# A change to a kernel

A Trainium2 kernel in raw Bass. Each change is traced through the code before it is run; then its result is given, and at the end why.

## The inputs

The reference program's inputs, by name, type and shape:

~~~text
x: float32 [128, 128, 128]
adj: float32 [128, 128, 128]
L0_gnn_W: float32 [128, 128]
L0_gnn_b: float32 [128]
L0_ffn_Wr: float32 [128, 8]
L0_ffn_br: float32 [8]
L0_ffn_ln_g: float32 [8, 128]
L0_ffn_ln_b: float32 [8, 128]
L0_ffn_W1: float32 [8, 128, 512]
L0_ffn_b1: float32 [8, 512]
L0_ffn_W2: float32 [8, 512, 128]
L0_ffn_b2: float32 [8, 128]
~~~

## The kernel

This version passes the check below. Parts that the changes do not touch are left out, as marked.

~~~python
from contextlib import ExitStack
import concourse.bass as bass
from concourse import mybir
F32, F16, BF16 = mybir.dt.float32, mybir.dt.float16, mybir.dt.bfloat16
I32, U32 = mybir.dt.int32, mybir.dt.uint32
ALU = mybir.AluOpType
ACT = mybir.ActivationFunctionType
AX = mybir.AxisListType
P = 128
EPS = 1e-5
TINY = 1.2e-38
WSCALE = 64.0
GPU = 4
WB = 16
RING_A, RING_B = 6, 4
def ge(eng, sem, count, most=None):
    if isinstance(count, int) and most is not None:
        count = min(count, most)
    if not isinstance(count, int) or count > 0:
        eng.wait_ge(sem, count)
class Time:
    def __init__(self, ring, i, k, active):
        self.ring, self.i, self.k, self.active = ring, i, k, active
    def unit(self, stage):
        m, r = self.i + (self.k - stage) // self.ring, (self.k - stage) % self.ring
        return self.ring * m + r, m, r
def steps(eng, ring, units, last_stage, step, start_round=None, after_first=None):
    def one(i, k, active):
        if k == 0 and start_round:
            start_round(i)
        step(Time(ring, i, k, active))
    def peeled(t):
        one(t // ring, t % ring, [0 <= t - s < units for s in range(last_stage + 1)])
    for t in range(2 * ring):
        peeled(t)
        if t == ring - 1 and after_first:
            after_first()
    with eng.Fori(2, units // ring) as i:
        for k in range(ring):
            one(i, k, [True] * (last_stage + 1))
    for t in range(units // ring * ring, units + last_stage):
        peeled(t)
class Offsets:
    def __init__(self, eng, name, table, most):
        self.eng, self.table, self.most = eng, table, most
        self.regs = [eng.alloc_register(f"{name}_offset{n}") for n in range(2 * (RING_B + 1))]
    def load(self, i):
        at = self.table[:, :, :].rearrange("o t n -> o (t n)")
        self.eng.load(self.regs, at[0:1, bass.ds(2 * RING_B * i, 2 * (RING_B + 1))])
        self.values = [self.eng.snap(reg, min_val=0, max_val=self.most) for reg in self.regs]
    def of(self, t, stage, n):
        return self.values[2 * (t.k - stage + RING_B) + n]
def pick(ap, u):
    return ap[bass.ds(u, 1)].rearrange("o n c d -> (o n) c d")
def gnn_moe(nc, x, adj, gnn_w, gnn_b, wr, br, ln_g, ln_b, w1, b1, w2, b2, out):
    B, N, D = x.shape
    E, _, H = w1.shape
    HJ = H // P
    TOKENS = B * N
    UNITS = B // GPU
    UW = GPU * P
    PAIRS = E * (E - 1) // 2
    SUBS = 2
    TW = SUBS * P
    TILES = (TOKENS + PAIRS * (TW - 1)) // TW
    TILES += -TILES % RING_B
    LISTS = TILES * SUBS
    ROW = 2 * D + 2
    PAD_ROW = TOKENS
    ROUNDS = B // WB
    BIAS = 2 * HJ
    assert N == P and D == P and B == P and H % TW == 0
    rows = nc.dram_tensor("token_rows", [TOKENS + 1, ROW], F32).ap()
    x_u = x.rearrange("(u c) n d -> u n c d", c=GPU)
    adj_u = adj.rearrange("(u c) n m -> u n c m", c=GPU)
    rows_u = rows[0:TOKENS, :].rearrange("(u c n) f -> u n c f", c=GPU, n=P)
    rows_c = rows[0:TOKENS, :].rearrange("(c n) f -> n c f", n=P)
    out_rows = out.rearrange("b n d -> (b n) d")
    with ExitStack() as ctx:
        def sb(name, shape, dt=F32, where=ctx):
            return where.enter_context(nc.sbuf_tensor(name, shape, dt))
        def sem(name):
            return ctx.enter_context(nc.semaphore(name))
        ident = sb("ident", [P, P])
        before = sb("before", [P, P], BF16)
# ... lines 86 to 109 left out
        keep = sb("keep", [P, PAIRS, B], BF16)
        iota_t = sb("iota_t", [1, TILES])
        a_ends = sb("a_ends", [1, E - 1])
        list_f = sb("list_f", [P, LISTS])
        logits = sb("logits", [P, B, E])
        list_i = sb("list_i", [P, LISTS], I32)
        pe_at = sb("pe_at", [1, TILES + 3 * RING_B, 2], I32)
        act_at = sb("act_at", [1, TILES + 3 * RING_B, 2], I32)
        with ExitStack() as a:
            x_in = sb("x_in", [P, RING_A, GPU, P], where=a)
            adj_in = sb("adj_in", [P, RING_A, GPU, P], where=a)
            pair_rows = sb("pair_rows", [P, RING_A, GPU, 2 * D], where=a)
            adjT = sb("adjT", [P, 3, UW], where=a)
            xd = sb("xd", [P, 2, GPU, P], where=a)
# ... lines 124 to 133 left out
            y = sb("y", [P, 2, 4 * GPU], where=a)
            dinv = sb("dinv", [P, RING_A, GPU], where=a)
            xs = sb("xs", [P, 2, GPU], where=a)
            nms = sb("nms", [P, 2, GPU], where=a)
            rt = sb("rt", [P, 2, GPU], where=a)
            ratio = sb("ratio", [P, RING_A, GPU], where=a)
        wab = sb("wab", [P, B, 2])
        wide = [sb(f"r_wide{n}", [P, B, E]) for n in range(2)]
# ... lines 142 to 155 left out
        list_t = sb("list_t", [P, LISTS])
        tq = sb("tq", [1, TILES, PAIRS], BF16)
        q_of = sb("q_of", [1, TILES])
        ta = sb("ta", [1, TILES])
        tb = sb("tb", [1, TILES])
        tile_row = sb("tile_row", [P, RING_B, SUBS, ROW])
        get_idx = sb("get_idx", [P, RING_B, SUBS], I32)
        put_idx = sb("put_idx", [P, RING_B, SUBS], I32)
        xh = sb("xh", [P, 2, TW], F16)
        xl = sb("xl", [P, 2, TW], F16)
        hid = sb("hid", [P, 2, HJ, TW])
        hid_h = sb("hid_h", [P, 2, 2, HJ, TW], F16)
        hid_l = sb("hid_l", [P, 2, 2, HJ, TW], F16)
        yT = sb("yT", [P, 2, 2, TW])
        part = sb("part", [P, 2, SUBS, D])
        result = sb("result", [P, RING_B, SUBS, D])
        bank = [ctx.enter_context(nc.psum_tensor(f"bank{n}", [P, 512], F32)) for n in range(8)]
        x_ld = [sem(f"x_ld{r}") for r in range(RING_A)]
        adj_ld = [sem(f"adj_ld{r}") for r in range(RING_A)]
        rows_st = [sem(f"rows_st{r}") for r in range(RING_A)]
        small_ld, w1_ld, w2_ld = sem("small_ld"), sem("w1_ld"), sem("w2_ld")
        pad_st, wab_st = sem("pad_st"), sem("wab_st")
        filled, consts = sem("filled"), sem("consts")
        prep_ps, prep_ok = sem("prep_ps"), sem("prep_ok")
        (stats_ok, mv_ok, ve_ok, z_ok, y_ok, dinv_ok, xs1_ok, xs_ok, xd_ok, adjT_ps, adjT_ok, agg_ps,
         agg_ok, dsum_ps, dsum_ok, gnn_ps, relu_ok, x1_ok, xn_ok, rt_ok, ratio_ok, xnT_ps,
         xnT_ok, lg_ps, lg_ok) = (sem("a_" + n) for n in (
             "stats", "mv", "ve", "z", "y", "dinv", "xs1", "xs", "xd", "adjT_ps", "adjT", "agg_ps", "agg",
             "dsum_ps", "dsum", "gnn_ps", "relu", "x1", "xn", "rt", "ratio", "xnT_ps", "xnT",
             "lg_ps", "lg"))
        link, gap_ok, exp_ok, wab_ok, count_ok, prefix_ps = (sem("r_" + n) for n in (
            "link", "gap", "exp", "wab", "count", "prefix_ps"))
        hot_ok, acc_ps, acc_used, list_sum, list_ok, table_ok, shift_ps = (sem("r_" + n) for n in (
            "hot", "acc_ps", "acc_used", "list_sum", "list", "table", "shift_ps"))
        scaled_ok, high_ok, low_ok = sem("w_scaled"), sem("w_high"), sem("w_low")
        row_ld = [sem(f"row_ld{r}") for r in range(RING_B)]
        (get_idx_ok, put_idx_ok, xT_ps, xh_ok, xl_ok, z_ps, hid_ok, hh_ok, hl_ok, y_ps, yT_ok, back_ps,
         part_ok, res_ok, out_st) = (sem("b_" + n) for n in (
             "get_idx", "put_idx", "xT_ps", "xh", "xl", "z_ps", "hid", "hh", "hl", "y_ps", "yT",
             "back_ps", "part", "res", "out_st"))
        STAT2 = 5
        STEPS_A = UNITS + STAT2
        SMALL = 8
        FILLS, CONSTS = 5, 15
        block = ctx.enter_context(nc.Block())
        def rows_left(eng):
            for r in range(RING_A):
                eng.wait_ge(rows_st[r], 16 * ((UNITS - r + RING_A - 1) // RING_A))
        @block.sync
        def _(sp):
            def small(dst, src):
                sp.dma_start(dst, src).then_inc(small_ld, 16)
            small(gnn_w_in[:, :], gnn_w)
            small(gnn_b_row[:, :], gnn_b.rearrange("(a d) -> a d", a=1))
            small(wr_sb[:, :], wr)
            small(ln_in[0:E, :], ln_g)
            small(ln_in[E:2 * E, :], ln_b)
            small(b1_in[:, :], b1.rearrange("e (j p) -> (e j) p", p=P))
            small(b2_in[:, :], b2)
            small(br_all[:, :], br.partition_broadcast(P))
            def step(t):
                if t.active[0]:
                    u, m, r = t.unit(0)
                    ge(sp, x1_ok, u - RING_A + 1)
                    sp.dma_start(x_in[:, r], pick(x_u, u)).then_inc(x_ld[r], 16)
                    ge(sp, z_ok, u - RING_A + 1)
                    ge(sp, adjT_ps, u - RING_A + 1)
                    sp.dma_start(adj_in[:, r], pick(adj_u, u)).then_inc(adj_ld[r], 16)
                if t.active[7]:
                    u, m, r = t.unit(7)
                    ge(sp, xn_ok, u + 1)
                    sp.dma_start(pick(rows_u, u)[:, :, 0:2 * D], pair_rows[:, r]).then_inc(rows_st[r], 16)
            def experts_weights():
                sp.dma_start(w1_f[:, :, :], w1.rearrange("e p h -> p e h")).then_inc(w1_ld, 16)
                sp.dma_start(w2_f[:, :, :].rearrange("p e (j d) -> p (e j) d", j=HJ),
                             w2.rearrange("e (j p) d -> p (e j) d", p=P)).then_inc(w2_ld, 16)
            steps(sp, RING_A, UNITS, 7, step, after_first=experts_weights)
            sp.wait_ge(consts, CONSTS)
            sp.dma_start(rows[TOKENS:TOKENS + 1, :], zero_row[:, :]).then_inc(pad_st, 16)
            sp.wait_ge(wab_ok, 1)
            sp.dma_start(rows_c[:, :, 2 * D:2 * D + 2], wab[:, :, :]).then_inc(wab_st, 16)
            sp.wait_ge(pad_st, 16)
            sp.wait_ge(wab_st, 16)
            rows_left(sp)
            sp.wait_ge(out_st, 16 * SUBS * TILES)
        @block.gpsimd
        def _(pool):
            def fill(ap, value):
                pool.memset(ap, value).then_inc(filled, 1)
            def const(ins):
                ins.then_inc(consts, 1)
            fill(ident[:, :], 0.0)
            fill(before[:, :], 1.0)
            fill(keep[:, :, :], 1.0)
            fill(ones_b[:, :], 1.0)
            fill(neg_half[:, :], -0.5)
            pool.wait_ge(filled, FILLS)
# ... lines 253 to 256 left out
            const(pool.affine_select(out=keep[:, :, :], in_=keep[:, :, :], compare_op=ALU.is_gt, fill=0.0,
                                     base=0, pattern=[[0, PAIRS], [1, B]], channel_multiplier=0))
            for ap, pattern, base, per_row in ((iota_e, [[1, E]], -E, 0), (iota_q, [[1, PAIRS]], 0, 0),
                                               (iota_lo, [[1, P]], 0, 0), (iota_hi, [[1, LISTS]], 0, 0),
                                               (number, [[P, WB]], 1, 1),
                                               (round_base, [[WB * P, ROUNDS]], 0, 0),
                                               (iota_t, [[1, TILES]], 0, 0)):
                const(pool.iota(ap[:, :], pattern=pattern, base=base, channel_multiplier=per_row,
                                allow_small_or_imprecise_dtypes=True))
            const(pool.memset(zero_row[:, :], 0.0))
# ... lines 267 to 272 left out
            const(last)
            def step(t):
                if t.active[4]:
                    u, m, r = t.unit(4)
                    ge(pool, relu_ok, u + 1)
                    ge(pool, rows_st[r], 16 * m)
                    pool.tensor_tensor(pair_rows[:, r, :, D:2 * D], x_in[:, r], relu[:, r % 2],
                                       ALU.add).then_inc(x1_ok, 1)
                if t.active[0] or t.active[STAT2]:
                    u, m, r = t.unit(0)
                    ge(pool, z_ok, u + 1)
                    ge(pool, xs_ok, u - 1, UNITS)
                    ge(pool, xn_ok, u - STAT2 - 1)
                    ge(pool, ratio_ok, u - STAT2 - 1)
                    pool.tensor_tensor(y[:, r % 2], z[:, r % 2], neg_half[:, :], ALU.pow).then_inc(y_ok, 1)
            steps(pool, RING_A, UNITS, STAT2, step)
            for n, split in enumerate((w1_s, w2_s)):
                pool.wait_ge(high_ok, n + 1)
                pool.tensor_tensor(split[:, :, 1, :], w_s[:, :, :], split[:, :, 0, :],
                                   ALU.subtract).then_inc(low_ok, 1)
            pool.wait_ge(list_ok, 1)
            pool.wait_ge(wab_st, 16)
            pool.wait_ge(pad_st, 16)
            rows_left(pool)
            last_row, last_token = pool.to_reg(TOKENS), pool.to_reg(TOKENS - 1)
            def scatter(u, r, sub):
                pool.indirect_dma_start(
                    out_rows, bass.IndirectOffsetOnAxis(ap=put_idx[:, r, sub:sub + 1].bitcast(U32), axis=0),
                    result[:, r, sub, :], None,
                    bounds_check=last_token, oob_is_err=False).then_inc(out_st, 16)
            def step_b(t):
                if t.active[6]:
                    u6, _, r6 = t.unit(6)
                    ge(pool, out_st, 16 * SUBS * u6)
                    ge(pool, res_ok, u6 + 1)
                    ge(pool, put_idx_ok, u6 + 1)
                if t.active[1]:
                    u1, _, r1 = t.unit(1)
                    ge(pool, get_idx_ok, u1 + 1)
                    ge(pool, res_ok, u1 - RING_B + 1)
                if t.active[5]:
                    u, m, r = t.unit(5)
                    pool.tensor_copy(put_idx[:, r, :], list_i[:, bass.ds(SUBS * u, SUBS)]).then_inc(put_idx_ok, 1)
                if t.active[6]:
                    scatter(u6, r6, 0)
                if t.active[1]:
                    for sub in range(SUBS):
                        pool.indirect_dma_start(
                            tile_row[:, r1, sub, :], None, rows[:, :],
                            bass.IndirectOffsetOnAxis(ap=get_idx[:, r1, sub:sub + 1].bitcast(U32), axis=0),
                            bounds_check=last_row, oob_is_err=False).then_inc(row_ld[r1], 16)
                if t.active[0]:
                    u, m, r = t.unit(0)
                    ge(pool, row_ld[r], 16 * SUBS * m)
                    pool.tensor_copy(get_idx[:, r, :], list_i[:, bass.ds(SUBS * u, SUBS)]).then_inc(get_idx_ok, 1)
                if t.active[6]:
                    scatter(u6, r6, 1)
            steps(pool, RING_B, TILES, 6, step_b)
        @block.scalar
        def _(act):
            def step(t):
                if t.active[2]:
                    u, m, r = t.unit(2)
                    ge(act, xs_ok, u + 1)
                    ge(act, agg_ps, u - 1)
                    for c in range(GPU):
                        last = act.activation(xd[:, r % 2, c], x_in[:, r, c], ACT.Identity,
                                              bias=nms[:, r % 2, c:c + 1], scale=xs[:, r % 2, c:c + 1])
                    last.then_inc(xd_ok, 1)
                if t.active[0]:
                    u, m, r = t.unit(0)
                    ge(act, adjT_ps, u + 1)
                    ge(act, agg_ps, u - 2)
                    ge(act, dsum_ps, u - 2)
                    act.activation(adjT[:, r % 3], bank[r % 2][:, :], ACT.Copy).then_inc(adjT_ok, 1)
                if t.active[3]:
                    u, m, r = t.unit(3)
                    ge(act, gnn_ps, u + 1)
                    ge(act, x1_ok, u - 1)
                    for c in range(GPU):
                        last = act.activation(relu[:, r % 2, c], bank[4 + r % 2][:, c * P:(c + 1) * P],
                                              ACT.Relu, scale=dinv[:, r, c:c + 1])
                    last.then_inc(relu_ok, 1)
                if t.active[2]:
                    u, m, r = t.unit(2)
                    ge(act, agg_ps, u + 1)
                    ge(act, gnn_ps, u - 1)
                    act.activation(aggT[:, r % 2], bank[2][:, :], ACT.Copy).then_inc(agg_ok, 1)
                    ge(act, dsum_ps, u + 1)
                    act.activation(degsum[:, r % 2], bank[3][0:1, :], ACT.Copy).then_inc(dsum_ok, 1)
                if t.active[7]:
                    u, m, r = t.unit(7)
                    ge(act, xnT_ps, u + 1)
                    ge(act, lg_ps, u - 1)
                    act.activation(xnT[:, r % 2], bank[6][:, :], ACT.Copy).then_inc(xnT_ok, 1)
            act.wait_ge(prep_ok, 3)
            steps(act, RING_A, UNITS, 7, step)
            act.wait_ge(w1_ld, 16)
            for e in range(E):
# ... lines 372 to 376 left out
            act.activation(sm["e"][:, :], sm["t1"][:, :], ACT.Exp).then_inc(exp_ok, 1)
            act.wait_ge(low_ok, 1)
            act.wait_ge(w2_ld, 16)
            act.activation(w_s[:, :, :], w2_f[:, :, :], ACT.Copy, scale=WSCALE).then_inc(scaled_ok, 1)
            act.wait_ge(scaled_ok, 2)
            act.activation(w2_s[:, :, 0, :], w_s[:, :, :], ACT.Copy).then_inc(high_ok, 1)
            act.wait_ge(table_ok, 1)
            bias_of = biases[:, :, :].rearrange("p e n -> p (e n)")
            act_offset = Offsets(act, "act", act_at, BIAS * (E - 1))
            def expert(t, n):
                if t.active[3]:
                    u, m, r = t.unit(3)
                    e = act_offset.of(t, 3, n)
                    ge(act, hl_ok, 2 * u + n - 1)
                    for j in range(HJ):
                        if j % 2 == 0:
                            ge(act, z_ps, 4 * u + (2 * n + j // 2 + 1))
                        last = act.activation(hid[:, n, j], bank[2 * n + j // 2][:, j % 2 * TW:(j % 2 + 1) * TW],
                                              ACT.Gelu, bias=bias_of[:, bass.ds(e + j, 1)], scale=1.0 / WSCALE)
                    last.then_inc(hid_ok, 1)
                if t.active[4]:
                    u, m, r = t.unit(4)
                    e = act_offset.of(t, 4, n)
                    ge(act, y_ps, 2 * u + n + 1)
                    ge(act, back_ps, u - 1)
                    act.activation(yT[:, r % 2, n], bank[5 + n][:, 0:TW], ACT.Identity,
                                   bias=bias_of[:, bass.ds(e + HJ, 1)], scale=1.0 / WSCALE).then_inc(yT_ok, 1)
            def step_b(t):
                expert(t, 0)
                if t.active[2]:
                    u, m, r = t.unit(2)
                    ge(act, xT_ps, u + 1)
                    ge(act, z_ps, 4 * u - 4)
                    act.activation(xh[:, r % 2], bank[4][:, 0:TW], ACT.Copy).then_inc(xh_ok, 1)
                expert(t, 1)
            steps(act, RING_B, TILES, 4, step_b, start_round=act_offset.load)
        @block.tensor
        def _(pe):
# ... lines 415 to 420 left out
            pe.wait_ge(prep_ok, 3)
            def step(t):
                if t.active[0]:
                    u, m, r = t.unit(0)
                    ge(pe, adj_ld[r], 16 * m + 16)
                    ge(pe, adjT_ok, u - 1)
                    for c in range(GPU):
                        last = pe.transpose(bank[r % 2][:, c * P:(c + 1) * P], adj_in[:, r, c], ident[:, :])
                    last.then_inc(adjT_ps, 1)
                if t.active[3]:
                    u, m, r = t.unit(3)
                    ge(pe, agg_ok, u + 1)
                    ge(pe, dsum_ok, u + 1)
                    ge(pe, relu_ok, u - 1)
                if t.active[8]:
                    u8, _, r8 = t.unit(8)
                    ge(pe, xnT_ok, u8 + 1)
                    ge(pe, lg_ok, u8)
                for c in range(GPU):
                    cols = slice(c * P, (c + 1) * P)
                    if t.active[3]:
                        o = bank[4 + r % 2][:, cols]
                        pe.matmul(o, aggT[:, r % 2, cols], gnn_wT[:, :], start=True, stop=False)
                        last = pe.matmul(o, degsum[:, r % 2, cols], gnn_b_row[:, :], start=False, stop=True)
                        if c == GPU - 1:
                            last.then_inc(gnn_ps, 1)
                    if t.active[8]:
                        last = pe.matmul(bank[7][:, c * E:(c + 1) * E], xnT[:, r8 % 2, cols], wr_sb[:, :],
                                         start=True, stop=True)
                        if c == GPU - 1:
                            last.then_inc(lg_ps, 1)
                if t.active[2]:
                    u, m, r = t.unit(2)
                    ge(pe, xd_ok, u + 1)
                    ge(pe, adjT_ok, u + 1)
                    ge(pe, agg_ok, u)
                    for c in range(GPU):
                        last = pe.matmul(bank[2][:, c * P:(c + 1) * P], xd[:, r % 2, c],
                                         adjT[:, r % 3, c * P:(c + 1) * P], start=True, stop=True)
                    last.then_inc(agg_ps, 1)
                    ge(pe, dsum_ok, u)
                    for c in range(GPU):
                        last = pe.matmul(bank[3][0:1, c * P:(c + 1) * P], dinv[:, r, c:c + 1],
                                         adjT[:, r % 3, c * P:(c + 1) * P], start=True, stop=True)
                    last.then_inc(dsum_ps, 1)
                if t.active[7]:
                    u, m, r = t.unit(7)
                    ge(pe, xn_ok, u + 1)
                    ge(pe, xnT_ok, u)
                    for c in range(GPU):
                        last = pe.transpose(bank[6][:, c * P:(c + 1) * P], pair_rows[:, r, c, 0:D], ident[:, :])
                    last.then_inc(xnT_ps, 1)
            steps(pe, RING_A, UNITS, 8, step)
            pe.wait_ge(w1_ld, 16)
            for n in range(E * HJ):
# ... lines 476 to 481 left out
            pe.matmul(bank[2][:, 0:PAIRS], ones_b[:, :], row_count[:, :], start=True,
                      stop=True).then_inc(prefix_ps, 1)
            with pe.Fori(0, ROUNDS) as n:
                pe.wait_ge(acc_used, n + 1)
                for c in range(WB):
                    pe.wait_ge(hot_ok, WB * n + (c + 1))
                    last = pe.matmul(bank[3][:, 0:LISTS], lo_hot[:, c % 8], hi_hot[:, c % 8],
                                     start=(c == 0), stop=(c == WB - 1))
                    last.then_inc(acc_ps, 1)
            pe.wait_ge(low_ok, 2)
            pe.wait_ge(table_ok, 1)
            w1_at = w1_s[:, :, :, :].rearrange("p e l h -> p (e l h)")
            w2_at = w2_s[:, :, :, :].rearrange("p e l h -> p (e l h)")
            pe_offset = Offsets(pe, "pe", pe_at, 2 * H * (E - 1))
            def expert(t, n):
                if t.active[3]:
                    u, m, r = t.unit(3)
                    at = pe_offset.of(t, 3, n)
                    ge(pe, xh_ok, u + 1)
                    ge(pe, xl_ok, u + 1)
                    ge(pe, hid_ok, 2 * u + n - 1)
                    for j in range(HJ):
                        o = bank[2 * n + j // 2][:, j % 2 * TW:(j % 2 + 1) * TW]
                        high = w1_at[:, bass.ds(at + j * P, P)]
                        pe.matmul(o, high, xh[:, r % 2], start=True, stop=False)
                        pe.matmul(o, high, xl[:, r % 2], start=False, stop=False)
                        last = pe.matmul(o, w1_at[:, bass.ds(at + (H + j * P), P)], xh[:, r % 2],
                                         start=False, stop=True)
                        if j % 2 == 1:
                            last.then_inc(z_ps, 1)
                if t.active[4]:
                    u, m, r = t.unit(4)
                    at = pe_offset.of(t, 4, n)
                    ge(pe, yT_ok, 2 * u + n - 1)
                    ge(pe, hl_ok, 2 * u + n + 1)
                    o = bank[5 + n][:, 0:TW]
                    for j in range(HJ):
                        high = w2_at[:, bass.ds(at + j * P, P)]
                        pe.matmul(o, high, hid_h[:, r % 2, n, j], start=(j == 0), stop=False)
                        pe.matmul(o, high, hid_l[:, r % 2, n, j], start=False, stop=False)
                        last = pe.matmul(o, w2_at[:, bass.ds(at + (H + j * P), P)], hid_h[:, r % 2, n, j],
                                         start=False, stop=(j == HJ - 1))
                    last.then_inc(y_ps, 1)
            def step_b(t):
                expert(t, 0)
                if t.active[5]:
                    u, m, r = t.unit(5)
                    ge(pe, yT_ok, 2 * u + 2)
                    ge(pe, res_ok, u)
                    for sub in range(SUBS):
                        for n in range(2):
                            last = pe.transpose(bank[7][:, (SUBS * sub + n) * D:(SUBS * sub + n + 1) * D],
                                                yT[:, r % 2, n, sub * P:(sub + 1) * P], ident[:, :])
                    last.then_inc(back_ps, 1)
                if t.active[2]:
                    u, m, r = t.unit(2)
                    ge(pe, row_ld[r], 16 * SUBS * (m + 1))
                    ge(pe, xh_ok, u)
                    ge(pe, xl_ok, u)
                    for sub in range(SUBS):
                        last = pe.transpose(bank[4][:, sub * P:(sub + 1) * P], tile_row[:, r, sub, 0:D],
                                            ident[:, :])
                    last.then_inc(xT_ps, 1)
                expert(t, 1)
            steps(pe, RING_B, TILES, 5, step_b, start_round=pe_offset.load)
        @block.vector
        def _(dve):
            dve.wait_ge(prep_ps, 1)
            dve.tensor_copy(gnn_wT[:, :], bank[0][:, 0:P]).then_inc(prep_ok, 1)
            dve.tensor_scalar(lnT[:, 0:E], bank[0][:, P:P + E], WSCALE, None, ALU.mult)
            dve.tensor_copy(lnT[:, E:2 * E], bank[0][:, P + E:P + 2 * E]).then_inc(prep_ok, 1)
            dve.tensor_copy(biases[:, :, 0:HJ], bank[0][:, 2 * P:2 * P + E * HJ].rearrange(
                "p (e j) -> p e j", j=HJ))
            dve.tensor_copy(biases[:, :, HJ], bank[0][:, 3 * P:3 * P + E]).then_inc(prep_ok, 1)
            for n in range(2):
                dve.memset(z[:, n, :], 1.0)
            def step(t):
                norm1, norm2 = t.active[0], t.active[STAT2]
                u, m, r = t.unit(0)
# ... lines 561 to 574 left out
                if t.active[9]:
                    u9, _, r9 = t.unit(9)
                    ge(dve, lg_ps, u9 + 1)
                    dve.tensor_tensor(logits[:, bass.ds(GPU * u9, GPU), :],
                                      bank[7][:, 0:GPU * E].rearrange("p (c e) -> p c e", e=E),
                                      ratio[:, r9].unsqueeze(2).to_broadcast([P, GPU, E]),
# ... lines 581 to 587 left out
                if norm1 or norm2:
# ... lines 589 to 591 left out
                    if norm2:
                        last = dve.tensor_scalar(z[:, r % 2, 2 * GPU:3 * GPU], mv2[:, r2 % 2, :, 1], EPS, None,
                                                 ALU.add)
                        last.then_inc(ve_ok, 1)
                    if norm1:
                        dve.tensor_scalar(z[:, r % 2, 0:GPU], mv1[:, r % 2, :, 1], EPS, None, ALU.add)
                        last = dve.tensor_scalar(z[:, r % 2, GPU:2 * GPU], deg[:, r % 2], TINY, None, ALU.max)
                    if norm2:
                        ge(dve, ve_ok, u2 + 1)
# ... lines 601 to 603 left out
                if t.active[1]:
                    u1, _, r1 = t.unit(1)
                    ge(dve, y_ok, u1 + 1)
                    ge(dve, relu_ok, u1 - RING_A + 1)
                    dve.scalar_tensor_tensor(dinv[:, r1], deg[:, r1 % 2], 0.0, y[:, r1 % 2, GPU:2 * GPU],
                                             ALU.is_gt, ALU.mult).then_inc(dinv_ok, 1)
# ... lines 610 to 627 left out
                if t.active[STAT2 + 1]:
# ... lines 629 to 632 left out
                    last.then_inc(xn_ok, 1)
            steps(dve, RING_A, UNITS, 9, step)
            made = [0]
            def then(ins):
                made[0] += 1
                ins.then_inc(link, 1)
                dve.wait_ge(link, made[0])
# ... lines 640 to 642 left out
            big0, big1 = (t[:, :, :] for t in wide)
            per_e = lambda ap: ap[:, :].unsqueeze(2).to_broadcast([P, B, E])
            per_c = lambda ap: ap[:, :].unsqueeze(1).to_broadcast([P, B, E])
            s = {n: t[:, :] for n, t in sm.items()}
            lg = logits[:, :, :]
# ... lines 648 to 654 left out
            then(dve.tensor_reduce(s["w2"], big1, AX.X, ALU.max))
            dve.tensor_tensor(s["t1"], s["w2"], s["m1"], ALU.subtract).then_inc(gap_ok, 1)
            then(dve.tensor_tensor(big0, big1, per_e(sm["w2"]), ALU.is_equal))
            then(dve.tensor_tensor(big0, big0, per_c(iota_e), ALU.mult))
            then(dve.tensor_reduce(s["i1"], big0, AX.X, ALU.min))
            dve.wait_ge(exp_ok, 1)
            then(dve.tensor_scalar(s["t2"], s["e"], 1.0, None, ALU.add))
            then(dve.reciprocal(s["w1"], s["t2"]))
            then(dve.tensor_tensor(s["w2"], s["e"], s["w1"], ALU.mult))
# ... lines 664 to 667 left out
            then(dve.tensor_tensor(s["t2"], s["first"], s["w2"], ALU.mult))
            dve.tensor_tensor(s["w1"], s["w1"], s["t1"], ALU.subtract)
            then(dve.tensor_tensor(s["w2"], s["w2"], s["t2"], ALU.subtract))
            dve.tensor_tensor(wab[:, :, 0], s["w2"], s["t1"], ALU.add)
            dve.tensor_tensor(wab[:, :, 1], s["w1"], s["t2"], ALU.add).then_inc(wab_ok, 1)
            dve.tensor_scalar(s["a"], s["a"], float(E), None, ALU.add)
            then(dve.tensor_scalar(s["b"], s["b"], float(E - 1), None, ALU.add))
            then(dve.tensor_scalar(s["t2"], s["a"], -0.5, E - 1.5, ALU.mult, ALU.add))
            then(dve.tensor_tensor(s["t2"], s["t2"], s["a"], ALU.mult))
# ... lines 677 to 684 left out
            dve.wait_ge(prefix_ps, 1)
            then(dve.tensor_scalar(tiles_i[:, :], bank[2][:, 0:PAIRS], float(TW - 1), None, ALU.add))
            then(dve.tensor_scalar(tiles_i[:, :], tiles_i[:, :], TW.bit_length() - 1, None, ALU.logical_shift_right))
            then(dve.tensor_copy(tiles_f[:, :], tiles_i[:, :]))
            then(dve.tensor_tensor_scan(tiles_end[:, :], ones_b[:, 0:PAIRS], tiles_f[:, :], 0.0, ALU.mult, ALU.add))
            then(dve.tensor_tensor(slot_base[:, :], tiles_end[:, :], tiles_f[:, :], ALU.subtract))
            then(dve.tensor_scalar(slot_base[:, :], slot_base[:, :], float(TW), -1.0, ALU.mult, ALU.add))
            then(dve.tensor_tensor(slot_base[:, :], slot_base[:, :], bank[1][:, 0:PAIRS], ALU.add))
            then(dve.tensor_tensor(rank[:, :, :], rank[:, :, :],
# ... lines 694 to 696 left out
            then(dve.tensor_copy(slot_i[:, :], s["slot"]))
            then(dve.tensor_scalar(part_i[:, :], slot_i[:, :], P - 1, None, ALU.bitwise_and))
            dve.tensor_copy(s["lo"], part_i[:, :])
            then(dve.tensor_scalar(slot_i[:, :], slot_i[:, :], P.bit_length() - 1, None, ALU.logical_shift_right))
            dve.tensor_copy(s["hi"], slot_i[:, :]).then_inc(acc_used, 1)
            dve.wait_ge(acc_used, 1)
            with dve.Fori(0, ROUNDS) as n:
                for c in range(WB):
                    if c >= 8:
                        dve.wait_ge(acc_ps, WB * n + (c - 7))
                    col = bass.ds(WB * n + c, 1)
                    dve.tensor_scalar(lo_hot[:, c % 8], iota_lo[:, :], sm["lo"][:, col],
                                      number[:, c:c + 1], ALU.is_equal, ALU.mult)
                    dve.tensor_scalar(hi_hot[:, c % 8], iota_hi[:, :], sm["hi"][:, col], None,
                                      ALU.is_equal).then_inc(hot_ok, 1)
                dve.wait_ge(acc_ps, WB * n + WB)
                dve.tensor_scalar(list_t[:, :], bank[3][:, 0:LISTS], 0.0, round_base[:, bass.ds(n, 1)],
                                  ALU.is_gt, ALU.mult)
                dve.tensor_tensor(list_f[:, :], list_f[:, :], bank[3][:, 0:LISTS], ALU.add).then_inc(acc_used, 1)
                dve.wait_ge(acc_used, n + 2)
                dve.tensor_tensor(list_f[:, :], list_f[:, :], list_t[:, :], ALU.add).then_inc(list_sum, 1)
                dve.wait_ge(list_sum, n + 1)
            then(dve.tensor_scalar(list_t[:, :], list_f[:, :], 0.0, float(PAD_ROW + 1), ALU.is_equal, ALU.mult))
            dve.scalar_tensor_tensor(list_i[:, :], list_f[:, :], -1.0, list_t[:, :], ALU.add,
                                     ALU.add).then_inc(list_ok, 1)
            then(dve.tensor_tensor(tq[:, :, :], iota_t[:, :].unsqueeze(2).to_broadcast([1, TILES, PAIRS]),
                                   tiles_end[0:1, :].unsqueeze(1).to_broadcast([1, TILES, PAIRS]), ALU.is_ge))
            then(dve.tensor_reduce(q_of[:, :], tq[:, :, :], AX.X, ALU.add))
            then(dve.tensor_scalar(q_of[:, :], q_of[:, :], float(PAIRS - 1), None, ALU.min))
            then(dve.tensor_tensor(tq[:, :, 0:E - 1], q_of[:, :].unsqueeze(2).to_broadcast([1, TILES, E - 1]),
                                   a_ends[:, :].unsqueeze(1).to_broadcast([1, TILES, E - 1]), ALU.is_ge))
            then(dve.tensor_reduce(ta[:, :], tq[:, :, 0:E - 1], AX.X, ALU.add))
            here = slice(RING_B, RING_B + TILES)
            dve.tensor_scalar(pe_at[:, here, 0], ta[:, :], float(2 * H), None, ALU.mult)
            dve.tensor_scalar(act_at[:, here, 0], ta[:, :], float(BIAS), None, ALU.mult)
            then(dve.tensor_scalar(tb[:, :], ta[:, :], 0.5, -(E - 1.5), ALU.mult, ALU.add))
            then(dve.tensor_tensor(tb[:, :], tb[:, :], ta[:, :], ALU.mult))
            then(dve.tensor_tensor(tb[:, :], tb[:, :], q_of[:, :], ALU.add))
            dve.wait_ge(shift_ps, 1)
            dve.tensor_tensor(biases[:, :, 0:HJ], biases[:, :, 0:HJ],
                              bank[0][:, 0:E * HJ].rearrange("p (e j) -> p e j", j=HJ), ALU.add)
            dve.tensor_scalar(pe_at[:, here, 1], tb[:, :], 1.0, float(2 * H), ALU.add, ALU.mult)
            dve.tensor_scalar(act_at[:, here, 1], tb[:, :], 1.0, float(BIAS), ALU.add,
                              ALU.mult).then_inc(table_ok, 1)
            def split(t, n):
                if t.active[3]:
                    u, m, r = t.unit(3)
                    ge(dve, y_ps, 2 * u + n - 3)
                    ge(dve, hid_ok, 2 * u + n + 1)
                    dve.tensor_copy(hid_h[:, r % 2, n], hid[:, n]).then_inc(hh_ok, 1)
                    ge(dve, hh_ok, 2 * u + n + 1)
                    dve.tensor_tensor(hid_l[:, r % 2, n], hid[:, n], hid_h[:, r % 2, n],
                                      ALU.subtract).then_inc(hl_ok, 1)
            def step_b(t):
                split(t, 0)
                if t.active[5]:
                    u, m, r = t.unit(5)
                    ge(dve, back_ps, u + 1)
                    for sub in range(SUBS):
                        o = bank[7][:, SUBS * sub * D:(SUBS * sub + 1) * D]
                        last = dve.scalar_tensor_tensor(part[:, r % 2, sub], o, tile_row[:, r, sub, 2 * D:2 * D + 1],
                                                        tile_row[:, r, sub, D:2 * D], ALU.mult, ALU.add)
                    last.then_inc(part_ok, 1)
                    ge(dve, part_ok, u + 1)
                    ge(dve, out_st, 16 * SUBS * (u - RING_B + 2))
                    for sub in range(SUBS):
                        o = bank[7][:, (SUBS * sub + 1) * D:(SUBS * sub + 2) * D]
                        last = dve.scalar_tensor_tensor(result[:, r, sub], o,
                                                        tile_row[:, r, sub, 2 * D + 1:2 * D + 2],
                                                        part[:, r % 2, sub], ALU.mult, ALU.add)
                    last.then_inc(res_ok, 1)
                if t.active[2]:
                    u, m, r = t.unit(2)
                    ge(dve, xh_ok, u + 1)
                    ge(dve, z_ps, 4 * u - 4)
                    dve.tensor_tensor(xl[:, r % 2], bank[4][:, 0:TW], xh[:, r % 2], ALU.subtract).then_inc(xl_ok, 1)
                split(t, 1)
            steps(dve, RING_B, TILES, 5, step_b)
def kernel(x, adj, L0_gnn_W, L0_gnn_b, L0_ffn_Wr, L0_ffn_br, L0_ffn_ln_g, L0_ffn_ln_b, L0_ffn_W1,
           L0_ffn_b1, L0_ffn_W2, L0_ffn_b2):
    import numpy as np
    import concourse.bacc as bacc
    from concourse.bass_utils import run_bass_kernel_spmd
    nc = bacc.Bacc("TRN2", target_bir_lowering=False, num_devices=1)
    given = {"x": x, "adj": adj, "gnn_w": L0_gnn_W, "gnn_b": L0_gnn_b, "wr": L0_ffn_Wr, "br": L0_ffn_br,
             "ln_g": L0_ffn_ln_g, "ln_b": L0_ffn_ln_b, "w1": L0_ffn_W1, "b1": L0_ffn_b1,
             "w2": L0_ffn_W2, "b2": L0_ffn_b2}
    arrays = {f"in_{n}": np.ascontiguousarray(a) for n, a in given.items()}
    args = [nc.dram_tensor(n, a.shape, mybir.dt.from_np(a.dtype), kind="ExternalInput").ap()
            for n, a in arrays.items()]
    out = nc.dram_tensor("out", x.shape, F32, kind="ExternalOutput").ap()
    gnn_moe(nc, *args, out)
    return run_bass_kernel_spmd(nc, [arrays], core_ids=[0]).results[0]["out"]
~~~

## The check

Each version is built for the chip and then run in the instruction-level simulator with its race detector on. The run must end, and the outputs must be finite and agree with the reference within bounds. A version can fail by a data race, a semaphore race, a deadlock, NaN or inf, wrong values, a read of memory that it has not written, or a refusal by the build. The simulator fills memory that was never written with NaN and refuses most reads of bytes that still belong to an earlier tile.

## Change 1, to the kernel above

~~~diff
--- before.py
+++ after.py
@@ -24,18 +24,18 @@
     def unit(self, stage):
         m, r = self.i + (self.k - stage) // self.ring, (self.k - stage) % self.ring
         return self.ring * m + r, m, r
-def steps(eng, ring, units, last_stage, step, start_round=None, after_first=None):
+def steps(eng, ring, units, last_stage, step, start_round=None, after_first=None, head=2):
     def one(i, k, active):
         if k == 0 and start_round:
             start_round(i)
         step(Time(ring, i, k, active))
     def peeled(t):
         one(t // ring, t % ring, [0 <= t - s < units for s in range(last_stage + 1)])
-    for t in range(2 * ring):
+    for t in range(head * ring):
         peeled(t)
         if t == ring - 1 and after_first:
             after_first()
-    with eng.Fori(2, units // ring) as i:
+    with eng.Fori(head, units // ring) as i:
         for k in range(ring):
             one(i, k, [True] * (last_stage + 1))
     for t in range(units // ring * ring, units + last_stage):
@@ -189,10 +189,11 @@
             "hot", "acc_ps", "acc_used", "list_sum", "list", "table", "shift_ps"))
         scaled_ok, high_ok, low_ok = sem("w_scaled"), sem("w_high"), sem("w_low")
         row_ld = [sem(f"row_ld{r}") for r in range(RING_B)]
+        out_st = [sem(f"out_st{r}") for r in range(RING_B)]
         (get_idx_ok, put_idx_ok, xT_ps, xh_ok, xl_ok, z_ps, hid_ok, hh_ok, hl_ok, y_ps, yT_ok, back_ps,
-         part_ok, res_ok, out_st) = (sem("b_" + n) for n in (
+         part_ok, res_ok) = (sem("b_" + n) for n in (
              "get_idx", "put_idx", "xT_ps", "xh", "xl", "z_ps", "hid", "hh", "hl", "y_ps", "yT",
-             "back_ps", "part", "res", "out_st"))
+             "back_ps", "part", "res"))
         STAT2 = 5
         STEPS_A = UNITS + STAT2
         SMALL = 8
@@ -237,7 +238,8 @@
             sp.wait_ge(pad_st, 16)
             sp.wait_ge(wab_st, 16)
             rows_left(sp)
-            sp.wait_ge(out_st, 16 * SUBS * TILES)
+            for r in range(RING_B):
+                sp.wait_ge(out_st[r], 16 * SUBS * (TILES // RING_B))
         @block.gpsimd
         def _(pool):
             def fill(ap, value):
@@ -295,15 +297,9 @@
             pool.wait_ge(pad_st, 16)
             rows_left(pool)
             last_row, last_token = pool.to_reg(TOKENS), pool.to_reg(TOKENS - 1)
-            def scatter(u, r, sub):
-                pool.indirect_dma_start(
-                    out_rows, bass.IndirectOffsetOnAxis(ap=put_idx[:, r, sub:sub + 1].bitcast(U32), axis=0),
-                    result[:, r, sub, :], None,
-                    bounds_check=last_token, oob_is_err=False).then_inc(out_st, 16)
             def step_b(t):
                 if t.active[6]:
                     u6, _, r6 = t.unit(6)
-                    ge(pool, out_st, 16 * SUBS * u6)
                     ge(pool, res_ok, u6 + 1)
                     ge(pool, put_idx_ok, u6 + 1)
                 if t.active[1]:
@@ -314,7 +310,12 @@
                     u, m, r = t.unit(5)
                     pool.tensor_copy(put_idx[:, r, :], list_i[:, bass.ds(SUBS * u, SUBS)]).then_inc(put_idx_ok, 1)
                 if t.active[6]:
-                    scatter(u6, r6, 0)
+                    for sub in range(SUBS):
+                        pool.indirect_dma_start(
+                            out_rows,
+                            bass.IndirectOffsetOnAxis(ap=put_idx[:, r6, sub:sub + 1].bitcast(U32), axis=0),
+                            result[:, r6, sub, :], None,
+                            bounds_check=last_token, oob_is_err=False).then_inc(out_st[r6], 16)
                 if t.active[1]:
                     for sub in range(SUBS):
                         pool.indirect_dma_start(
@@ -325,8 +326,6 @@
                     u, m, r = t.unit(0)
                     ge(pool, row_ld[r], 16 * SUBS * m)
                     pool.tensor_copy(get_idx[:, r, :], list_i[:, bass.ds(SUBS * u, SUBS)]).then_inc(get_idx_ok, 1)
-                if t.active[6]:
-                    scatter(u6, r6, 1)
             steps(pool, RING_B, TILES, 6, step_b)
         @block.scalar
         def _(act):
@@ -758,7 +757,7 @@
                                                         tile_row[:, r, sub, D:2 * D], ALU.mult, ALU.add)
                     last.then_inc(part_ok, 1)
                     ge(dve, part_ok, u + 1)
-                    ge(dve, out_st, 16 * SUBS * (u - RING_B + 2))
+                    ge(dve, out_st[r], 16 * SUBS * m)
                     for sub in range(SUBS):
                         o = bank[7][:, (SUBS * sub + 1) * D:(SUBS * sub + 2) * D]
                         last = dve.scalar_tensor_tensor(result[:, r, sub], o,
@@ -771,7 +770,7 @@
                     ge(dve, z_ps, 4 * u - 4)
                     dve.tensor_tensor(xl[:, r % 2], bank[4][:, 0:TW], xh[:, r % 2], ALU.subtract).then_inc(xl_ok, 1)
                 split(t, 1)
-            steps(dve, RING_B, TILES, 5, step_b)
+            steps(dve, RING_B, TILES, 5, step_b, head=3)
 def kernel(x, adj, L0_gnn_W, L0_gnn_b, L0_ffn_Wr, L0_ffn_br, L0_ffn_ln_g, L0_ffn_ln_b, L0_ffn_W1,
            L0_ffn_b1, L0_ffn_W2, L0_ffn_b2):
     import numpy as np
~~~

### Trace

1. The diff, hunk by hunk.
 - `steps` gains `head=2`, which replaces the constant 2 in the peeled rounds and in `Fori`.
 - `out_st` changes from one semaphore to four, `out_st{r}`.
 - Sync's last wait becomes four waits of `16 * SUBS * (TILES // RING_B)`.
 - On GpSimd, `scatter` and `ge(pool, out_st, 16 * SUBS * u6)` are removed. Both scatters of a unit now go out together and increment `out_st[r6]`. The second no longer follows the `get_idx` copy.
 - VectorE's wait before `result` becomes `ge(dve, out_st[r], 16 * SUBS * m)`.
 - VectorE's phase B uses `head=3`.

2. `head`. The other callers keep 2, so their trips are unchanged. With `head=3`, `range(12)` is peeled, `Fori(3, TILES // 4)` follows, and the tail starts at `TILES`. TILES is rounded up to a multiple of `RING_B`, and TOKENS alone gives 64 tiles, so there are at least 16 rounds. No step is skipped or repeated.
 Could a loop wait ask for zero? At i=3, k=0, stage 5 gives `m = 3 + (-5)//4 = 1`, so the first loop wait is 32. With two peeled rounds, i=2, k=0 would give m=0, and the third peeled round avoids that.

3. Counts on `out_st[r]`. Two scatters of 16 make 32 per unit. For u=0..3, m=0 and there is no wait. Unit 4 waits for 32 on slot 0, which is unit 0 complete. A middle unit 41 has m=10, r=1 and waits for 320, which is units 1,5,...,37 complete. The last unit has m = TILES/4-1 and waits for all its predecessors in that slot. Sync waits for 32·TILES/4 on each of the four, the full total.
 Is `result[:, r]` therefore safe to overwrite? Its only earlier reader in that slot is unit u-4, and the wait names it. This closes.

4. Can another unit's increments meet a wait for 32m? Unit u's scatters are issued after `ge(pool, res_ok, u6 + 1)`. VectorE raised that count after waiting for `out_st[r]` at 32m. So slot r never holds two units' scatters in flight. The two scatters of one unit do share the semaphore, but no wait stands at an odd multiple of 16. The DMA rule that an intermediate value says nothing is respected. No semaphore race here.

5. Deadlock. VectorE at step t finishes unit t-5 and needs the scatter of unit t-9, issued at GpSimd's step t-3. That step needs `res_ok` through unit t-9 and, for the gather, `res_ok >= t-7`, which is through unit t-8. All come from VectorE steps before t. No cycle appears.

6. DRAM destination. More scatters can now overlap in time. Rows in `out_rows` come from `list_i`, one slot per token and expert pair, and padding is `PAD_ROW = TOKENS`, above `last_token`, so it is dropped. Do two scatters name one row? Each token belongs to one pair, so rows are unique. The two scatters of one unit were already both in flight before the change. The list construction is partly left out: step closes only on the printed use.

7. The removed wait, `ge(pool, out_st, 16 * SUBS * u6)`, also guarded `put_idx`. At step t it meant units 0..t-7 were complete. In the same step `pool.tensor_copy(put_idx[:, r, :], ...)` writes for unit t-5, in slot (t-5)%4, whose earlier reader is the scatter of unit t-9, issued at step t-3. Does anything still order that scatter before the copy?
 From `ge(pool, res_ok, u6 + 1)`: unit t-6 is done, so VectorE saw the scatter of t-10. That is one unit short.
 From `ge(pool, res_ok, u1 - RING_B + 1)` with u1 = t-1: the count is t-4, so unit t-5 is done and VectorE had waited for the scatter of t-9. This is exactly enough. At t=9: `res_ok >= 5`, unit 4 done, scatter of unit 0 complete, then the copy for unit 4 into slot 0. At t=40: `res_ok >= 36`, unit 35 done, scatter 31 complete, copy for 35 into slot 3. The steady state is ordered.

8. The tail. That second wait sits under `if t.active[1]`, true only to t = TILES. Stage 5 runs to t = TILES+4. Take t = TILES+1: the copy is for unit TILES-4 into slot 0 and the earlier reader is unit TILES-8, scattered at step TILES-2. Waits in this step: `res_ok >= TILES-4`, so unit TILES-5 is done, so scatter TILES-9 is complete; and `put_idx_ok`, GpSimd's own. Scatter TILES-8 is first awaited by VectorE before the result of unit TILES-4, which GpSimd learns only at step TILES+2. For t = TILES+2, +3 and +4 the same gap stands, for units TILES-7, -6 and -5.
 Does a gather supply the edge? The gather of unit TILES-3 was issued after scatter TILES-8 and its completion is awaited by PE. The Trainium skill's DMA page says that when a later descriptor completes on one engine's queue, an earlier one is guaranteed to have finished reading but not writing, and that nothing orders DMAs across the 16 engines.

9. Is the index read part of the scatter in flight? The skill says GpSimd's Q7 cores generate the descriptors for its DMAs, so the indices may be consumed when descriptors are built. But it also says consecutive Pool instructions are not a barrier between cores, so program order gives no firm edge for bytes spread over 128 partitions. The kernel's matching copy waits `ge(pool, row_ld[r], 16 * SUBS * m)` before overwriting `get_idx`, so there an index buffer is held until the DMA completes. `put_idx` lacks the like in the last four copies. If the index read lasts until the DMA completes, this is a write over bytes still being read.

10. Remaining places. `tile_row` reuse by gathers still rests on `res_ok >= u1-3`, unchanged. `get_idx` keeps `row_ld`. `scatter` has no remaining caller. Three more semaphores fit.

11. Weighing. Counts, progress and `result` reuse close. The riskiest access is the `put_idx` copy at t = TILES+1..TILES+4, over indices of scatters that no wait shows complete. It is on every schedule unordered by semaphores; whether it counts turns on when the index bytes are read. The forecast leans to a data race there, with a pass close behind.

Verdict before the run: it fails with a data race (chance of passing: 42 in 100).

### Result

The version failed with a data race.

~~~text
RaceCondition: Single-core race (core 0)
WRITE(put_idx) without proper synchronization with prior op READ(put_idx) that updates out_st3 to 688, but this WRITE only waited on out_st3 >= 672.
Prior Instruction I-751 :  PL DMACopy out=[dt.float32@out_set:[[128, 16384], [1, 128]]] in=[dt.float32@result_set+768:[[1024, 128], [1, 128]], dt.uint32@put_idx_set+6:[[8, 128], [1, 1]], R[Pool_val_16383_557]] queue=qPoolDynamic mode=Copy oob_is_err=False cce_op=AluOpType.bypass single_packet=False ant_dge_precooked=False  update:S[out_st3]+=16
Current Instruction I-765 :  PL TensorCopy wait:S[b_put_idx]>=91 out=[dt.int32@put_idx_set+6:[[8, 128], [1, 2]]] in=[dt.int32@list_i_set+182:[[184, 128], [1, 2]]]  update:S[b_put_idx]++1
~~~

## Trying a fix

Step 8 finds it, with step 9. `list_i_set+182` is unit 91 of TILES = 92, so t = TILES+4, slot 3. Unit 87's first scatter raises `out_st3` to 688; only 672, through unit 83, is known. The copy needs its own wait for 32·m.

~~~diff
--- before.py
+++ after.py
@@ -309,4 +309,5 @@
                 if t.active[5]:
                     u, m, r = t.unit(5)
+                    ge(pool, out_st[r], 16 * SUBS * m)
                     pool.tensor_copy(put_idx[:, r, :], list_i[:, bass.ds(SUBS * u, SUBS)]).then_inc(put_idx_ok, 1)
                 if t.active[6]:
@@ -327,5 +328,5 @@
                     ge(pool, row_ld[r], 16 * SUBS * m)
                     pool.tensor_copy(get_idx[:, r, :], list_i[:, bass.ds(SUBS * u, SUBS)]).then_inc(get_idx_ok, 1)
-            steps(pool, RING_B, TILES, 6, step_b)
+            steps(pool, RING_B, TILES, 6, step_b, head=3)
         @block.scalar
         def _(act):
~~~

Unit 91 has m = 22, so its copy waits for 704 on `out_st3`, both scatters of unit 87 included. All four tail copies gain this edge. Unit u's own scatters follow the wait in GpSimd's order, so the count cannot race, and the awaited scatters were issued three steps earlier, so no cycle forms. `head=3` avoids a loop wait for zero at i=2, k=0. The remaining risk is the longer peeled program or a hidden later fault; a pass is likely. Chance of passing: 90 in 100.

The patched version passed the check.

The run confirms that the added wait closes the reported race; the patched version was not run on a chip. The patch cures the fault. In the steady state the order was already implied, so what it gives up is only in the drain: there GpSimd now holds each copy until the slot's earlier scatters finish. The need for `head=3` on GpSimd was not tested alone. No other printed place needs the same repair.

## Why change 1 failed

The deciding rule is the checker's: a write to `put_idx` has to be ordered after the scatter that reads those indices. In the passing kernel `ge(pool, out_st, 16 * SUBS * u6)` asked for 2880 at step 96, that is units 0 to 89, and so covered the earlier reader.

Harm on a chip is open: the Trainium skill's DMA page has Q7 cores build the descriptors, and the run does not show when they last read the indices.

The trace in hindsight. Step 8 decided it, with step 7, which holds for the steady state. The message names the last of the four copies. Likely the checker sees the three earlier ones as ordered through the gathers of units 89, 90 and 91, issued after the scatters of units 84, 85 and 86. No gather follows the scatter of unit 87. The added wait stands on all four. Step 9 left open how long the index read lasts; the message shows that program order on GpSimd is not enough for the checker, and settles nothing for the chip. Step 6 rested partly on left-out lines about row uniqueness; the report names no such pair, and the patched version passed.

To carry over. When a wait on a store's completion is removed because another wait implies it, check that the other wait still runs in the drain steps, where its stage condition may already be false. Do so for the index buffer as well as the data buffer.
